# A change to a kernel

A Trainium2 kernel in raw Bass. Each change is traced through the code before it is run; then its result is given, and at the end why.

## The inputs

The reference program's inputs, by name, type and shape:

~~~text
x: float32 [8, 256, 512]
ctx_2048: float32 [8, 256, 512]
mask_BxS2_bk0: bool [8, 256]
L0_xattn_q_w: float32 [512, 512]
L0_xattn_q_b: float32 [512]
L0_xattn_k_w: float32 [512, 512]
L0_xattn_k_b: float32 [512]
L0_xattn_v_w: float32 [512, 512]
L0_xattn_v_b: float32 [512]
L0_xattn_k_img_w: float32 [512, 512]
L0_xattn_k_img_b: float32 [512]
L0_xattn_v_img_w: float32 [512, 512]
L0_xattn_v_img_b: float32 [512]
L0_xattn_o_w: float32 [512, 512]
L0_xattn_o_b: float32 [512]
L0_xattn_norm_q_w: float32 [512]
L0_xattn_norm_k_w: float32 [512]
L0_xattn_norm_k_img_w: float32 [512]
L0_ffn_gate_weight: float32 [64, 512]
L0_ffn_w_gate: float32 [64, 512, 192]
L0_ffn_w_up: float32 [64, 512, 192]
L0_ffn_w_down: float32 [64, 192, 512]
L1_ffn_gate_w: float32 [1408, 512]
L1_ffn_up_w: float32 [1408, 512]
L1_ffn_down_w: float32 [512, 1408]
L1_ffn_gate_s: float32 [1408]
L1_ffn_up_s: float32 [1408]
L1_ffn_down_s: float32 [512]
~~~

## The kernel

This version passes the check below. Parts that the changes do not touch are left out, as marked.

~~~python
from contextlib import ExitStack
import numpy as np
import concourse.bass as bass
from concourse import mybir
F32 = mybir.dt.float32
F32R = mybir.dt.float32r
F16 = mybir.dt.float16
I32 = mybir.dt.int32
U32 = mybir.dt.uint32
U8 = mybir.dt.uint8
ALU = mybir.AluOpType
ACT = mybir.ActivationFunctionType
AX = mybir.AxisListType
P = 128
B, S, D = 8, 256, 512
T = B * S
NT = T // P
TPB = S // P
DC = D // P
NH, HD = 16, 32
HG = P // HD
E, K, I = 64, 8, 192
NBLK = T * K // P + E
GB = 4
# ... lines 25 to 28 left out
F, FC = 1408, 1408 // P
# ... lines 30 to 32 left out
class Steps:
    def __init__(self, nc, ctx, name, names, lag=4):
        self.sem, self.names, self.lag, self.at = ctx.enter_context(nc.semaphore(name)), names, lag, 0
# ... lines 36 to 39 left out
        self.at = (self.at + 1) % len(self.names)
        ins.then_inc(self.sem, 1)
    def value(self, unit, name):
# ... lines 43 to 48 stand in the diff
    def __init__(self, nc, ctx, name, eng=None):
        self.sem, self.n, self.eng = ctx.enter_context(nc.semaphore(name)), 0, eng
    def __call__(self, ins):
# ... lines 52 to 58 stand in the diff
    with ExitStack() as ctx:
        sb = lambda name, shape, dt=F32: ctx.enter_context(nc.sbuf_tensor(name, shape, dt))
        ps = lambda name, shape, dt=F32: ctx.enter_context(nc.psum_tensor(name, shape, dt))
        sem = lambda name: ctx.enter_context(nc.semaphore(name))
        with ExitStack() as arriving:
# ... lines 64 to 71 stand in the diff
        kms, qms, krs, qrs = sb("kms", [P, 2]), sb("qms", [P, 2]), sb("krs", [P, 1]), sb("qrs", [P, 1])
        eps, minus_half, mean_w = sb("rms_eps", [P, 1]), sb("p_minus_half", [P, 1]), sb("mean_w", [P, P])
        pk, pv, pkT, pqT = [ps(n, [P, D]) for n in ("pk", "pv", "pkT", "pqT")]
# ... lines 75 to 77 left out
        s_rows, s_o, s_id, s_mean_w, s_eps, s_apart = sem("p_rows"), sem("p_o"), sem("p_id"), sem("p_mean_w"), sem("p_eps"), sem("p_apart")
        s_high, s_low, s_mean, s_centred, s_qw = sem("p_w_high"), sem("p_w_low"), sem("p_mean"), sem("p_centred"), sem("p_qw")
        peK, peV, peQ = [Steps(nc, ctx, "p_pe" + n, [n]) for n in "kvq"]
        peKT, peQT = [Steps(nc, ctx, "p_pe" + n, [n]) for n in ("kT", "qT")]
        dveC, dveX, dveV = Steps(nc, ctx, "p_dveC", ["low"]), Steps(nc, ctx, "p_dveX", ["low"]), Steps(nc, ctx, "p_dveV", ["vb"])
        dveK, dveQ = Steps(nc, ctx, "p_dveK", ["kb", "kr"]), Steps(nc, ctx, "p_dveQ", ["qb", "qr", "qn"])
        dveS = Steps(nc, ctx, "p_dveS", ["stats", "mv"])
        actC, actX = Steps(nc, ctx, "p_actC", ["high"]), Steps(nc, ctx, "p_actX", ["high"])
        actK, actQ = Steps(nc, ctx, "p_actK", ["sq", "sd", "kn"]), Steps(nc, ctx, "p_actQ", ["sq", "sd"])
        actKT, actQT = Steps(nc, ctx, "p_actKT", ["kT"]), Steps(nc, ctx, "p_actQT", ["qT"])
        poolR = Steps(nc, ctx, "p_poolR", ["var", "rstd"])
        block = ctx.enter_context(nc.Block())
# ... lines 90 to 93 left out
        def _(eng):
            def weights(w):
                for n in range(2):
                    half = slice(n * DC // 2, (n + 1) * DC // 2)
                    eng.dma_start(raw_w[:, w, half, :], wT_in[w][:, half, :]).then_inc(s_w[w][n], 16)
            def context(t):
                peV.wait(eng, t - CBUF, "v")
                eng.dma_start(raw_c[:, t % CBUF, :, :], ctxT_in[t, :, :, :]).then_inc(s_c[t % CBUF], 16)
            def tokens(n):
# ... lines 103 to 109 left out
                eng.dma_start(x_at(n, raw_x, raw_c), xT_in[t, :, :, :]).then_inc(s_xT[t // (NT - 1)], 16)
            def residual(n):
                eng.dma_start(X[:, 4 * n:4 * n + 4, :],
                              x_in.rearrange("(n t p) d -> n p t d", p=P, t=4)[n]).then_inc(s_x[n], 16)
# ... lines 114 to 117 left out
            eng.dma_start(three, rows_in[0:3, :].unsqueeze(0).to_broadcast([P, 3, D])).then_inc(s_rows, 16)
            context(1)
            eng.dma_start(two[:, :, :], rows_in[3:5, :].unsqueeze(0).to_broadcast([P, 2, D])).then_inc(s_rows, 16)
            tokens(0)
            residual(0)
            eng.dma_start(o_row, rows_in[5:6, :].to_broadcast([P, D])).then_inc(s_o, 16)
# ... lines 124 to 131 left out
        @block.gpsimd
        def _(eng):
# ... lines 134 to 136 left out
            eng.memset(mean_w[:, :], 1.0 / D).then_inc(s_mean_w, 1)
            eng.memset(ident[:, :], 0.0).then_inc(s_id, 1)
            eng.wait_ge(s_id, 1)
            eng.affine_select(out=ident[:, :], in_=ident[:, :], compare_op=ALU.not_equal, fill=1.0, base=0,
                              pattern=[[-1, P]], channel_multiplier=1).then_inc(s_id, 1)
            eng.wait_ge(s_eps, 2)
            eng.wait_ge(s_o, 16)
            for t in tiles:
                dveS.wait(eng, t, "mv")
                poolR.done(eng.tensor_scalar_add(rstd[:, t:t + 1], mv[:, t % 2, 1:2], LN_EPS), "var")
                poolR.wait(eng, t, "var")
                poolR.done(eng.tensor_tensor(rstd[:, t:t + 1], rstd[:, t:t + 1], minus_half[:, :], ALU.pow), "rstd")
                eng.tensor_tensor(X[:, t, :], X[:, t, :], o_row, ALU.add)
        @block.tensor
        def _(eng):
            for x in (peK, peV, peQ, peKT, peQT):
                x.start(eng)
            def products(psum, high, low, w, first, ready):
                for c in range(DC):
                    if first:
# ... lines 157 to 163 left out
            def k(t):
                actC.wait(eng, t, "high")
                actK.wait(eng, t - 1, "kn")
# ... lines 167 to 170 left out
            def q(t):
                actX.wait(eng, t, "high")
                dveQ.wait(eng, t - 2, "qn")
                peQ.done(products(pq[t % 2], x_at(t, xh, ch), x_at(t, xl, cl), 0, t == 0, lambda: dveX.wait(eng, t, "low")), "q")
            def turn_k(t):
# ... lines 176 to 188 stand in the diff
                for c in range(DC):
                    eng.wait_ge(s_w[0][c * 2 // DC], 16)
                    m = eng.matmul(pq[1][:, :], mean_w[:, :], raw_w[:, 0, c, :], start=c == 0, stop=c == DC - 1)
                m.then_inc(s_mean, 1)
                eng.wait_ge(s_id, 2)
            for s in range(NT - 1):
                k(s)
                v(s)
                if s == 0:
                    mean()
# ... lines 199 to 214 left out
        def _(eng):
# ... lines 216 to 240 left out
            def k_normed(t):
                deviation(actK, t, dveK, "kb", pk[:, :], kms)
                dveK.wait(eng, t, "kr")
                peKT.wait(eng, t - 1, "kT")
# ... lines 245 to 248 left out
                turned(actQT, t, peQT, "qT", qT, pqT, tile[t])
# ... lines 250 to 279 left out
        def _(eng):
# ... lines 281 to 310 left out
            def q_normed(t):
# ... lines 312 to 314 left out
                peQT.wait(eng, t - 1, "qT")
                dveQ.done(eng.scalar_tensor_tensor(qn, pq[t % 2][:, :], qrs[:, 0:1], w_row, ALU.mult, ALU.mult), "qn")
# ... lines 317 to 328 left out
            for s in range(NT - 1):
# ... lines 330 to 337 left out
                if s == 0:
                    eng.scalar_tensor_tensor(w_row, qn, -HD ** -0.5, w_row, ALU.mult, ALU.mult).then_inc(s_qw, 1)
# ... lines 340 to 359 left out
            q_normed(NT - 2)
            q_scaled(NT - 1)
# ... lines 362 to 368 stand in the diff
    ACT_HEAD = 2
    slots = range(SLOTS + 5)
    with ExitStack() as ctx:
# ... lines 372 to 378 stand in the diff
        pO = [ps(f"pO{j}", [P, S]) for j in range(2)]
        peS, peO = Steps(nc, ctx, "a_peS", ["S"]), Steps(nc, ctx, "a_peO", ["O"])
# ... lines 381 to 383 left out
        actE, actO = Steps(nc, ctx, "a_actE", ["E"]), Steps(nc, ctx, "a_actO", ["O"])
        poolN = Steps(nc, ctx, "a_poolN", ["N0", "N1"])
        zero, s_zero, s_rest = sb("zero", [P, D]), ctx.enter_context(nc.semaphore("a_zero")), ctx.enter_context(nc.semaphore("a_rest"))
        s_words = ctx.enter_context(nc.semaphore("a_words"))
        HIGHS, LOWS = range(8, 8 + DC), range(12, 12 + DC)
        s_wo, s_high = ctx.enter_context(nc.semaphore("a_wo")), ctx.enter_context(nc.semaphore("a_wo_high"))
        block = ctx.enter_context(nc.Block())
        @block.sync
        def _(eng):
            eng.dma_start(Wraw[:, :, :], a["attn_wT"][3]).then_inc(s_wo, 16)
# ... lines 394 to 400 left out
            eng.dma_start(ffn_gu[:, 0:half], a["ffn_gT"].rearrange("p c f -> p (c f)")).then_inc(s_words, 16)
            eng.dma_start(ffn_gu[:, half:2 * half], a["ffn_uT"].rearrange("p c f -> p (c f)")).then_inc(s_words, 16)
            eng.dma_start(ffn_d, a["ffn_dT"].rearrange("p f d -> p (f d)")).then_inc(s_words, 16)
# ... lines 404 to 411 left out
        def _(eng):
            for x in (peS, peT, peO):
                x.start(eng)
            def scores(s):
                u, x, b, g = place_of(s)
                actE.wait(eng, s - 2, "E")
                for h in range(TPB):
                    for i in range(PAIR):
                        rows = bass.ts(x * PAIR + i, HD)
                        m = eng.matmul(pS[s % 2][:, i, h, :], qT[rows, g, b * S + h * P:b * S + (h + 1) * P], kT[rows, g, bass.ts(b, S)],
                                       start=True, stop=True)
                peS.done(m, "S")
            def turn(s):
                u, x, b, g = place_of(s)
                for i in range(PAIR):
                    poolN.wait(eng, s, f"N{i}")
# ... lines 428 to 434 stand in the diff
                actO.wait(eng, u - 2, "O")
                for j in GH:
                    turned(eng, u, j)
                for kt in range(TPB):
                    for j in GH:
                        m = eng.matmul(pO[u % 2][bass.ts(j, HD), :], V[:, b * TPB + kt, g * P + j * HD:g * P + (j + 1) * HD],
                                       probT[:, u % 2, j, kt, :], start=kt == 0, stop=kt == TPB - 1)
# ... lines 442 to 450 left out
        def _(eng):
            for x in (dveM, dveR, dveT):
                x.start(eng)
            for s in slots:
                if s < SLOTS:
                    peS.wait(eng, s, "S")
                    actE.wait(eng, s - BUFS, "E")
                    dveM.done(eng.tensor_reduce(low[:, s % BUFS, :, :], pS[s % 2][:, :, :, :], axis=AX.X, op=ALU.min), "M")
                r = s - 1
                if 0 <= r < SLOTS:
                    actE.wait(eng, r, "E")
                    poolN.wait(eng, r - BUFS, "N1")
# ... lines 463 to 473 left out
        def _(eng):
            for x in (actE, actT, actO):
                x.start(eng)
            for s in slots:
                c = s - TURN
                if 0 <= c < SLOTS and c % PAIRS == ACT_HEAD // PAIR:
                    u, x, b, g = place_of(c)
                    peT.wait(eng, c, f"T{ACT_HEAD % PAIR}")
                    peO.wait(eng, u - 2, "O")
                    actT.done(eng.activation(probT[:, u % 2, ACT_HEAD, :, :], pT[ACT_HEAD % PAIR][:, :, :], ACT.Copy), f"T{ACT_HEAD}")
                if s < SLOTS:
                    dveM.wait(eng, s, "M")
                    peT.wait(eng, s - BUFS, f"T{PAIR - 1}")
                    dveR.wait(eng, s - BUFS, "R")
# ... lines 488 to 492 left out
                if s in HIGHS:
                    eng.wait_ge(s_wo, 16)
                    eng.activation(Wo[0][:, s - HIGHS[0], :], Wraw[:, s - HIGHS[0], :], ACT.Copy).then_inc(s_high, 1)
# ... lines 496 to 500 left out
        def _(eng):
            poolN.start(eng)
            eng.memset(zero[:, :], 0.0).then_inc(s_zero, 1)
            for s in range(SLOTS):
                dveR.wait(eng, s, "R")
                for i in range(PAIR):
                    w = prob[:, s % BUFS, i, :, :]
                    poolN.done(eng.tensor_tensor(w, w, inv[:, s % BUFS, i, :].unsqueeze(2).to_broadcast([P, TPB, S]), ALU.mult), f"N{i}")
                if s in LOWS:
                    c = s - LOWS[0]
                    eng.wait_ge(s_high, c + 1)
                    eng.tensor_tensor(Wo[1][:, c, :], Wraw[:, c, :], Wo[0][:, c, :].bitcast(F32), ALU.subtract)
def by_unit(eng, one, n, unroll, peel):
    assert (n - peel) % unroll == 0 and peel % unroll == 0
    with eng.Fori(0, (n - peel) // unroll) as i:
        for u in range(unroll):
# ... lines 517 to 523 stand in the diff
        sb = lambda name, shape, dt=F32: ctx.enter_context(nc.sbuf_tensor(name, shape, dt))
        ps = lambda name, shape, dt=F32: ctx.enter_context(nc.psum_tensor(name, shape, dt))
# ... lines 526 to 532 stand in the diff
        s_r, s_h, s_half, s_apart = sem("r_r"), [sem(f"r_h{i}") for i in range(HBUF)], sem("r_half"), sem("r_apart")
        peO, peH, peL = Steps(nc, ctx, "r_peO", ["o"]), Steps(nc, ctx, "r_peH", ["hT"]), Steps(nc, ctx, "r_peL", ["l"])
        dveO, dveX = Steps(nc, ctx, "r_dveO", ["oTl"]), Steps(nc, ctx, "r_dveX", ["x", "stats", "mv"])
        dveS = Steps(nc, ctx, "r_dveS", ["shift"])
        dveB = Steps(nc, ctx, "r_dveB", ["l", "top", "rest", "mask", "cum"])
        actO, actH, actT = Steps(nc, ctx, "r_actO", ["oTh"]), Steps(nc, ctx, "r_actH", ["h"]), Steps(nc, ctx, "r_actT", ["hT"])
        pool = Steps(nc, ctx, "r_pool", ["var", "rstd"])
        block = ctx.enter_context(nc.Block())
        @block.sync
        def _(eng):
            eng.dma_start(Wr[:, :, :], a["router_wT"]).then_inc(s_r, 16)
            for t in tiles:
                actH.wait(eng, t, "h")
                eng.dma_start(h_dram[bass.ts(t, P), :], h[:, t % HBUF, :]).then_inc(s_h[t % HBUF], 16)
            for s in s_h:
                eng.wait_ge(s, 16 * NT // HBUF)
# ... lines 549 to 559 left out
        @block.tensor
        def _(eng):
            for x in (peO, peH, peL):
                x.start(eng)
            def project_out(t):
                dveO.wait(eng, t, "oTl")
                dveX.wait(eng, t - 2, "x")
                for c in range(DC):
                    for n, (l, r) in enumerate(THREE):
                        m = eng.matmul(po[t % 2][:, :], oT[l][:, t % 2, c, :], Wo[r][:, c, :],
                                       start=c == 0 and n == 0, stop=c == DC - 1 and n == 2)
                peO.done(m, "o")
            def turn(t):
# ... lines 573 to 579 stand in the diff
                dveB.wait(eng, t - 2, "l")
                for c in range(DC):
                    m = eng.matmul(pl[t % 2][:, :], hT[:, t % 2, c, :], Wr[:, c, :], start=c == 0, stop=c == DC - 1)
# ... lines 583 to 592 left out
        @block.scalar
        def _(eng):
# ... lines 595 to 599 left out
            def norm(t):
                dveS.wait(eng, t, "shift")
                peH.wait(eng, t - HBUF, "hT")
                if t >= HBUF:
                    eng.wait_ge(s_h[t % HBUF], t // HBUF * 16)
                actH.done(eng.activation(h[:, t % HBUF, :], X[:, t, :], ACT.Identity, bias=lnp[:, t % 2, 1:2], scale=lnp[:, t % 2, 0:1]), "h")
            def turned(t):
                peH.wait(eng, t, "hT")
# ... lines 608 to 674 left out
def place(nc, a, W, Wgu, ffn_gu, s_ffn, L, mask16, cum16, m8, slot8, w8, blk_tok, endb, blk_tab, tab_dram):
    ROUND = 1.5 * 2.0 ** 23
    with ExitStack() as ctx:
        sb = lambda name, shape, dt=F32: ctx.enter_context(nc.sbuf_tensor(name, shape, dt))
        ps = lambda name, shape, dt=F32: ctx.enter_context(nc.psum_tensor(name, shape, dt))
        sem = lambda name: ctx.enter_context(nc.semaphore(name))
        before, ones16 = sb("before", [P, P], F16), sb("ones16", [P, P], F16)
# ... lines 682 to 692 left out
        both, part = key, key[:, :, :].bitcast(I32)
# ... lines 694 to 702 left out
        block = ctx.enter_context(nc.Block())
        @block.gpsimd
        def _(eng):
# ... lines 706 to 723 left out
            eng.tensor_tensor(marked[:, :, :], mask16[:, :, :], order[:, :].unsqueeze(1).to_broadcast([P, NT, E]), ALU.mult).then_inc(s_mark, 1)
        @block.tensor
        def _(eng):
            peL.start(eng)
            eng.wait_ge(s_signs, 1)
            eng.matmul(pcnt[:, :], ones16[:, :], cum16[:, NT - 1, :], start=True, stop=True).then_inc(s_count, 1)
# ... lines 730 to 759 left out
        def _(eng):
            for n in range(NWB):
                W.load(eng, n, n, W.s_landing[n])
            eng.dma_start(Wgu[:, :, :, :].rearrange("p n c f -> p (n c f)").bitcast(F32), ffn_gu).then_inc(s_ffn, 16)
# ... lines 764 to 769 left out
            eng.dma_start(blk_tab[0:1, :], tab_dram.rearrange("(o b) v -> o (b v)", o=1)).then_inc(s_tab2, 16)
            eng.wait_ge(s_tab2, 48)
        @block.vector
        def _(eng):
# ... lines 774 to 776 left out
            eng.tensor_tensor(L[:, :, :], L[:, :, :], m8[:, :, 0:1].to_broadcast([P, NT, E]), ALU.subtract).then_inc(s_sub, 1)
# ... lines 778 to 861 left out
class ExpertWeights:
    def __init__(self, nc, ctx, both, a):
        sb = lambda name, shape, dt=F32: ctx.enter_context(nc.sbuf_tensor(name, shape, dt))
        sem = lambda name: both.enter_context(nc.semaphore(name))
# ... lines 866 to 872 left out
    def load(self, eng, n, buf, landing):
        eng.dma_start(self.raw_gu[:, bass.ds(buf * DC, DC), :], self.a["exp_gu"][n]).then_inc(landing, 16)
        eng.dma_start(self.raw_d[:, bass.ds(buf * 2, 2), :], self.a["exp_d"][n]).then_inc(landing, 16)
# ... lines 876 to 903 left out
def each_group(eng, begin, groups, one):
# ... lines 905 to 908 left out
    with eng.Fori(0, (NBLK // GB - least) // four) as n:
        first = eng.snap(n * four + least, min_val=least, max_val=NBLK // GB - four)
        with eng.If(first < groups):
            with eng.Fori(0, four) as j:
                i = eng.snap(first + j, min_val=least, max_val=NBLK // GB - 1)
                with eng.If(i < groups):
                    one(i)
def norm_scales(nc, ctx, name, eng, link, mv, lnp, s_var, s_root):
    link(eng.tensor_scalar_add(mv[:, :, 1], mv[:, :, 1], LN_EPS))
    eng.sem_inc(s_var, 1)
# ... lines 919 to 936 stand in the diff
        px, pg, ph, py = [[ps(f"m_{n}{i}", [P, D]) for i in range(2)] for n in ("x", "g", "h", "y")]
        s_g, s_apart = [sem(f"m_g{u}") for u in range(GB)], sem("m_apart")
        s_y, s_clear = [sem(f"m_y{u}") for u in range(2)], sem("m_clear")
        held = spares[:, :, :].rearrange("p i (n d) -> p (i n) d", d=D)
        rounds = [range(WORDS * r, min(WORDS * (r + 1), FC)) for r in range(len(WORDS_AT))]
        s_words, dveD = [sem(f"m_words{r}") for r in range(len(rounds))], Steps(nc, ctx, "m_dveD", ["words"])
        peX, peG = Steps(nc, ctx, "m_peX", ["xT"]), Steps(nc, ctx, "m_peG", ["g"])
        peH, peY = Steps(nc, ctx, "m_peH", ["hT"]), Steps(nc, ctx, "m_peY", ["y"])
# ... lines 945 to 949 left out
        raw_rows = [W.raw_gu[:, :, :].rearrange("p c f -> p (c f)")[:, bass.ts(n, D)] for n in range(NWB * DC * 2 * I // D)] + [W.raw_d[:, n, :] for n in range(NWB * 2)]
# ... lines 951 to 957 left out
        def begun(eng, b, most=E - NWB):
            return eng.value_load(blk_tab[0:1, bass.ds((b + 2) * 2 + 1, 1)], min_val=0, max_val=most)
        def split_next(eng, e, first, part):
            with eng.If(e > 0):
                n = e + (NWB - 1)
                peY.wait(eng, first - 1, "y")
                part(eng, n, n % NWB)
        @block.sync
        def _(eng):
            def one(b, u):
                e = begun(eng, b)
                actY.wait(eng, b, "y")
                eng.dma_start(y_dram[bass.ts(b, P), :], y[:, u % 2, :]).then_inc(s_y[u % 2], 16)
# ... lines 971 to 989 left out
            for r, chunks in enumerate(rounds):
                if r > 0:
                    dveD.wait(eng, chunks[0] - 1, "words")
                for n, f in enumerate(chunks):
                    eng.dma_start(held[:, n, :], ffn_d[:, bass.ts(f, D)]).then_inc(s_words[r], 16)
# ... lines 995 to 1002 left out
            eng.sem_inc(s_over, 1)
        @block.gpsimd
        def _(eng):
# ... lines 1006 to 1008 left out
            def gather(i, u, half):
                if u == 0:
                    poolI.wait(eng, i, "idx")
                peX.wait(eng, (i - 1) * GB + u, "xT")
                apart(eng, s_apart)
                eng.indirect_dma_start(xg[:, u, :].bitcast(F32), None, h_dram, bass.IndirectOffsetOnAxis(ap=idx[half][:, u:u + 1], axis=0)).then_inc(s_g[u], 16)
# ... lines 1015 to 1031 left out
            with eng.Fori(0, (NBLK // GB - least) // four) as n:
                first = eng.snap(n * four + least, min_val=least, max_val=NBLK // GB - four)
# ... lines 1034 to 1039 left out
            eng.wait_ge(W.s_low_gu, E)
            eng.wait_ge(W.s_low_d, E)
            for k in early:
# ... lines 1043 to 1045 left out
                for i in firsts:
# ... lines 1047 to 1053 left out
                    eng.indirect_dma_start(raw_rows[n % len(raw_rows)], None, y_dram, bass.IndirectOffsetOnAxis(ap=slot8[:, i, k:k + 1], axis=0)).then_inc(s_early[n % AHEAD], 16)
# ... lines 1055 to 1057 left out
        def _(eng):
# ... lines 1059 to 1066 left out
            def needs(b, e):
                return [(sem, eng.snap(value)) for sem, value in ((W.s_low_gu, e + 1), (dveX.sem, dveX.value(b, "xTl")))]
# ... lines 1069 to 1077 left out
            def turn_hidden(b, u):
# ... lines 1079 to 1081 left out
                eng.transpose(ph[par][:, 0:P].bitcast(F32R), hid_r[:, par, 0:P], identr[:, :])
                peH.done(eng.transpose(ph[par][0:IB, P:2 * P].bitcast(F32R), hid_r[:, par, P:I], identr[:, :]), "hT")
            def down(b, u, e, buf):
                par = u % 2
                W.ready_d(eng, e)
                dveT.wait(eng, b, "hTl")
                actY.wait(eng, b - 2, "y")
                (high, low), at = W.d, buf * 2
                for n, (left, right) in enumerate(((hidTm[:, par, 0, :], high[:, at, :]), (hidTm[:, par, 0, :], low[:, at, :]),
                                                   (hidTm[:, par, 1, :], high[:, at + 1, :]), (hidTm[:, par, 1, :], low[:, at + 1, :]),
# ... lines 1092 to 1098 stand in the diff
            e, buf = entry(eng, 0)
            gate_up(0, 0, e, buf, needs(0, e))
# ... lines 1101 to 1125 left out
        def _(eng):
# ... lines 1127 to 1130 left out
            def turned(b, u):
                actX.wait(eng, b, "xTh")
                peG.wait(eng, b - 2, "g")
                dveX.done(eng.tensor_tensor(xT[1][:, u % 2, :, :], px[u % 2][:, :].rearrange("p (c n) -> p c n", c=DC),
                                            xT[0][:, u % 2, :, :].bitcast(F32), ALU.subtract), "xTl")
            def hidden(b, u):
                actS.wait(eng, b, "silu")
                peH.wait(eng, b - 2, "hT")
                dveH.done(eng.tensor_tensor(hid[:, u % 2, :], pg[u % 2][:, I:2 * I], act_g[:, u % 2, :], ALU.mult), "h")
            def lows(b, u):
# ... lines 1141 to 1143 left out
                dveT.done(eng.tensor_tensor(hidTl[:, par, :], ph[par][:, 0:P], hidTm[:, par, 0, :].bitcast(F32), ALU.subtract), "hTc")
                dveT.done(eng.tensor_tensor(hidTm[IB:P, par, 1, :], ph[par][0:IB, P:2 * P], hidTm[0:IB, par, 1, :].bitcast(F32), ALU.subtract), "hTl")
            all_bits = Wgu[:, :, :, :].rearrange("p n c f -> p (n c f)").bitcast(I32)
# ... lines 1147 to 1153 stand in the diff
            dveB.done(eng.memset(low_bits[:, :], 0), "bits")
            dveD.done(eng.memset(held[:, WORDS, :].bitcast(I32), 0), "words")
            eng.wait_ge(s_ffn, 16)
            turned(0, 0)
            turned(1, 1)
            W.low_gu(eng, 1, 1)
            hidden(0, 0)
            W.low_d(eng, 1, 1)
            def one(b, u, before, first):
                turned(b + 2, u + 2)
                if first and u == 0:
                    W.low_gu(eng, 2, 2)
                e = begun(eng, b - 1)
                split_next(eng, before, b - 2, W.low_d)
                split_next(eng, e, b - 1, W.low_gu)
# ... lines 1169 to 1212 left out
        def _(eng):
            for x in (actX, actS, actT, actY):
                x.start(eng)
            def turned(b, u):
                peX.wait(eng, b, "xT")
# ... lines 1218 to 1223 left out
            def highs(b, u):
                peH.wait(eng, b, "hT")
# ... lines 1226 to 1233 left out
            def one(i, u, before, first):
# ... lines 1235 to 1244 left out
                if not (first and u == 0):
                    out(b - 1, (u - 1) % GB, None if first and u < 3 else i * 32 + (u + 1) // 2 * 16)
# ... lines 1247 to 1249 left out
            W.high_gu(eng, 1, 1)
            W.high_d(eng, 1, 1)
            silu(0, 0)
            used = used_groups(eng, endb)
            def group(i, first):
                before = begun(eng, i * GB - 2)
                for u in range(GB):
                    before = one(i, u, before, first)
            group(0, True)
            each_group(eng, 1, used, lambda i: group(i, False))
# ... lines 1260 to 1266 stand in the diff
    ADDS = {0: 2, 1: 3, 2: 2, 3: 1, 4: 1, 8: 1}
    GATHERS = {1: 1, 2: 2, 3: 1, 4: 1, 5: 1, 6: 1, 7: 1}
    GATHERS_2, GATHERS_3 = {0: 2, 1: 2, 2: 2, 3: 1}, {4: 1, 5: 1, 6: 1, 7: 1, 8: 1, 9: 1, 10: 2}
    with ExitStack() as held_here:
        sb = lambda name, shape, dt=F32: held_here.enter_context(nc.sbuf_tensor(name, shape, dt))
        ps = lambda name, shape, dt=F32: held_here.enter_context(nc.psum_tensor(name, shape, dt))
        sem = lambda name: ctx.enter_context(nc.semaphore(name))
        Wdn = sb("ffn_d", [P, FC, D], F32R)
        hT = [sb(f"hT_{h}", [P, FC, S], F32R) for h in ("high", "low")]
        G = sb("G", [P, TPB, K, D])
        memT, mem = sb("memT_sb", [P, DC, S]), sb("mem_sb", [P, TPB, D])
# ... lines 1278 to 1289 stand in the diff
        prT = sb("mpT", [P, TPB, TPB, P])
        gs, us, ds_ = sb("gate_s", [P, FC]), sb("up_s", [P, FC]), sb("down_s", [P, D])
        gl, hid, o = sb("gl", [P, 2, S]), sb("f_hid", [P, 2, S]), sb("f_o", [P, TPB, D])
        ones, minus_half = sb("f_ones", [P, 1]), sb("minus_half", [P, TPB])
        odd_f, odd, exact = o[:, 0, :], sb("odd", [P, 1]), sb("exact", [1, 1], I32)
        px, py = [[ps(f"f_{n}{i}", [P, D]) for i in range(2)] for n in ("x", "y")]
        pgu, psc = [ps(f"f_g{i}", [P, D]) for i in range(GUB)], ps("f_sc", [P, TPB, S])
# ... lines 1297 to 1318 left out
        def _(eng):
# ... lines 1320 to 1323 left out
            def load(b):
                eng.dma_start(mem[:, :, :], a["mem"][:, bass.ts(b, TPB), :]).then_inc(s_mem, 16)
            load_T(0)
            eng.dma_start(open8[:, :, :], a["mask"].unsqueeze(0).to_broadcast([P, B, S])).then_inc(s_m, 16)
            added.wait(eng, 0, f"k{K - 2}_{TPB - 1}")
# ... lines 1329 to 1333 left out
            added.wait(eng, 0, f"k{K - 1}_{TPB - 1}")
            apart(eng, s_apart)
            eng.dma_start(Wdn[:, :, :].rearrange("p f d -> p (f d)").bitcast(F32), ffn_d).then_inc(s_ffn, 16)
# ... lines 1337 to 1339 left out
            def one(b, more, more2, late=0):
# ... lines 1341 to 1344 left out
                for i in TI:
                    dveY.wait(eng, b, f"o{i}")
                    eng.dma_start(out[bass.ts(b * TPB + i, P), :], o[:, i, :]).then_inc(s_o[i], 16)
# ... lines 1348 to 1351 left out
        def _(eng):
# ... lines 1353 to 1355 left out
            def gather(b, which):
                for i, k in which:
# ... lines 1358 to 1361 left out
                    eng.indirect_dma_start(G[:, i, k, :], None, y_dram,
                                           bass.IndirectOffsetOnAxis(ap=slot8[:, t, k:k + 1], axis=0)).then_inc(s_g[i][k], 16)
# ... lines 1364 to 1376 left out
            eng.wait_ge(s_over, 1)
# ... lines 1378 to 1404 left out
        def _(eng):
# ... lines 1406 to 1428 left out
            def turn_probs(b):
                for i in TI:
                    actC.wait(eng, b, f"e{i}")
                    for kt in range(TPB):
                        m = eng.transpose(ppT[:, i, bass.ts(kt, P)].bitcast(F32R), pr_r[:, i, bass.ts(kt, P)], identr[:, :])
                    peC.done(m, f"pT{i}")
            def read(b):
                actC.wait(eng, b, f"pT{TPB - 1}")
                eng.wait_ge(s_mem, (b + 1) * 16)
                for i in TI:
                    for kt in range(TPB):
                        m = eng.matmul(px[i][:, :], prT[:, i, kt, :], mem[:, kt, :], start=kt == 0, stop=kt == TPB - 1)
                    peC.done(m, f"r{i}")
# ... lines 1442 to 1448 stand in the diff
            eng.wait_ge(s_odd, 1)
            eng.matmul(py[0][0:1, 0:1], odd[:, :], ones[:, :], start=True, stop=True).then_inc(s_sum, 1)
# ... lines 1451 to 1473 left out
            def down(b, more, way):
                eng.wait_ge(s_ffn, 32)
# ... lines 1476 to 1504 left out
        @block.vector
        def _(eng):
            for x in (dveA, dveC, dveH, dveY):
# ... lines 1508 to 1514 stand in the diff
                if k > 0:
                    dveA.wait(eng, b, f"k{k - 1}_{i}")
                eng.wait_ge(s_g[i][k], b * 16)
                dveA.done(eng.scalar_tensor_tensor(X[:, t, :], G[:, i, k, :], w8[:, t, k:k + 1], X[:, t, :], ALU.mult, ALU.add), f"k{k}_{i}")
            def moments(b, step, tag, last, written, st, m):
                for i in TI:
# ... lines 1521 to 1523 left out
                    step.done(eng.bn_stats(st[:, i, :], X[:, b * TPB + i, :]), f"st{tag}{i}")
# ... lines 1525 to 1595 left out
            for i in TI:
                added.wait(eng, 0, f"k{K - 1}_{i}")
# ... lines 1598 to 1645 left out
        def _(eng):
            for x in (actC, actG, actH):
                x.start(eng)
            eng.wait_ge(s_over, 1)
# ... lines 1650 to 1665 left out
            def exps(b):
                for i in TI:
                    dveC.wait(eng, b, f"nmax{i}")
                    peC.wait(eng, b - 1, f"pT{i}")
                    dveC.wait(eng, b - 1, f"inv{i}")
                    actC.done(eng.activation(pr[:, i, :], score[:, i, :], ACT.Exp, bias=nmax[:, i, 1:2], accum_out=tot[:, i:i + 1]), f"e{i}")
            def turned_probs(b):
                peC.wait(eng, b, f"pT{TPB - 1}")
# ... lines 1674 to 1710 left out
def build(nc, a, out):
    h_dram = nc.dram_tensor("h_rows", (T, D), F32).ap()
    y_dram = nc.dram_tensor("y_rows", (NBLK * P, D), F32).ap()
    tab_dram = nc.dram_tensor("block_table", (NTAB, 2), I32).ap()
# ... lines 1715 to 1724 stand in the diff
        low_bits = sb("low_bits", [P, D], I32)
# ... lines 1726 to 1735 stand in the diff
        s_over = ctx.enter_context(nc.semaphore("s_over"))
        with ExitStack() as moe:
# ... lines 1738 to 1745 stand in the diff
    tok = f["ctx_2048"].reshape(NT, P, DC, P)
    mem = f["ctx_2048"].reshape(B, S, DC, P)
    down = f["L0_ffn_w_down"]
    gu = np.concatenate([f["L0_ffn_w_gate"], f["L0_ffn_w_up"]], axis=2)
    return {
        "x": f["x"].reshape(T, D),
        "xT": np.ascontiguousarray(f["x"].reshape(NT, P, DC, P).transpose(0, 3, 2, 1)),
        "ctxT": np.ascontiguousarray(tok.transpose(0, 3, 2, 1)),
        "attn_wT": np.stack([chunks(f["L0_xattn_" + n + "_w"].T) for n in ("q", "k_img", "v_img", "o")]),
        "rows": np.stack([f["L0_xattn_" + n] for n in ("norm_k_img_w", "q_b", "k_img_b", "v_img_b", "norm_q_w", "o_b")]),
        "router_wT": chunks(f["L0_ffn_gate_weight"].T),
        "exp_gu": np.ascontiguousarray(gu.reshape(E, DC, P, 2 * I).transpose(0, 2, 1, 3)),
        "exp_d": np.stack([down[:, 0:P], np.concatenate([down[:, P:I]] * 2, axis=1)], axis=2),
# ... lines 1759 to 1778 left out
~~~

## The check

Each version is built for the chip and then run in the instruction-level simulator with its race detector on. The run must end, and the outputs must be finite and agree with the reference within bounds. A version can fail by a data race, a semaphore race, a deadlock, NaN or inf, wrong values, a read of memory that it has not written, or a refusal by the build. The simulator fills memory that was never written with NaN and refuses most reads of bytes that still belong to an earlier tile.

## Change 1, to the kernel above

~~~diff
--- before.py
+++ after.py
@@ -43,6 +43,10 @@
         return (unit + self.lag) * len(self.names) + self.names.index(name) + 1
     def wait(self, eng, unit, name):
         eng.wait_ge(self.sem, self.value(unit, name))
+def two_names(nc, ctx, name, shape):
+    with ExitStack() as first:
+        rows = first.enter_context(nc.sbuf_tensor(name, shape, F32))
+    return rows, ctx.enter_context(nc.sbuf_tensor(name + "_r", shape, F32R))
 def apart(eng, sem):
     eng.sem_inc(sem, 1)
 class Chain:
@@ -52,7 +56,7 @@
         self.n += 1
         ins.then_inc(self.sem, 1)
         self.eng.wait_ge(self.sem, self.n)
-def project(nc, x_in, xT_in, ctxT_in, wT_in, rows_in, X, qT, kT, V, ident, scratch, spare_row):
+def project(nc, x_in, xT_in, ctxT_in, wT_in, rows_in, X, qT, kT, V, ident, identr, scratch, scratch_r, spare_row):
     LAG, TURN = 2, 3
     tiles, CBUF = range(NT), 2
     ORDER = (1, 2, 0)
@@ -64,8 +68,9 @@
             raw_w, raw_c, raw_x = [arriving.enter_context(nc.sbuf_tensor(f"raw_{n}", [P, k, DC, w], F32)) for n, k, w in (("w", 3, D), ("c", CBUF, P), ("x", 1, P))]
         Wl, cl, xl = [sb(f"low_{n}", [P, k, DC, w], F32R) for n, k, w in (("w", 3, D), ("c", CBUF, P), ("x", 1, P))]
         Wh, ch, xh = [sb(f"high_{n}", [P, k, DC, w], F32R) for n, k, w in (("w", 3, D), ("c", CBUF, P), ("x", 1, P))]
-        scratch = scratch[:, :, :].rearrange("p i (n d) -> p (i n) d", d=D)
+        scratch, scratch_r = [x[:, :, :].rearrange("p i (n d) -> p (i n) d", d=D) for x in (scratch, scratch_r)]
         kn, qn, q_row, k_row = [scratch[:, i, :] for i in range(4)]
+        kn_r, qn_r = [scratch_r[:, i, :] for i in range(2)]
         two = sb("two_rows", [P, 2, D])
         v_row, w_row, o_row = two[:, 0, :], two[:, 1, :], spare_row
         stats, mv, rstd = sb("ln1_stats", [P, 2, 6]), sb("ln1_mv", [P, 2, 2]), sb("ln1_scale", [P, NT])
@@ -176,13 +181,13 @@
                 actK.wait(eng, t, "kn")
                 actKT.wait(eng, t - 1, "kT")
                 for c in range(DC):
-                    m = eng.transpose(pkT[:, bass.ts(c, P)], kn[:, bass.ts(c, P)], ident[:, :])
+                    m = eng.transpose(pkT[:, bass.ts(c, P)].bitcast(F32R), kn_r[:, bass.ts(c, P)], identr[:, :])
                 peKT.done(m, "kT")
             def turn_q(t):
                 dveQ.wait(eng, t, "qn")
                 actQT.wait(eng, t - 1, "qT")
                 for c in range(DC):
-                    m = eng.transpose(pqT[:, bass.ts(c, P)], qn[:, bass.ts(c, P)], ident[:, :])
+                    m = eng.transpose(pqT[:, bass.ts(c, P)].bitcast(F32R), qn_r[:, bass.ts(c, P)], identr[:, :])
                 peQT.done(m, "qT")
             def mean():
                 eng.wait_ge(s_mean_w, 1)
@@ -362,7 +367,7 @@
             q_normed(NT - 1)
             v_bias(NT - 1)
     return [s_qw, s_mean, s_centred, s_high, s_low, s_mean_w, s_eps, s_id, s_o, s_rows] + [x.sem for x in (peK, peV, peQ, peKT, peQT, dveC, dveX, dveV, dveK, dveQ, dveS, actC, actX, actK, actQ, actKT, actQT, poolR)]
-def attend(nc, a, used_up, qT, kT, V, Wraw, Wo, ident, y_dram, ffn_gu, ffn_d):
+def attend(nc, a, used_up, qT, kT, V, Wraw, Wo, identr, y_dram, ffn_gu, ffn_d):
     GH, PAIR, UNITS = range(HG), 2, B * DC
     PAIRS = HG // PAIR
     SLOTS, BUFS, TURN = UNITS * PAIRS, 4, 3
@@ -372,7 +377,7 @@
         sb = lambda name, shape, dt=F32: ctx.enter_context(nc.sbuf_tensor(name, shape, dt))
         ps = lambda name, shape, dt=F32: ctx.enter_context(nc.psum_tensor(name, shape, dt))
         low, tot, inv = [sb(n, [P, BUFS, PAIR, TPB]) for n in ("low", "tot", "inv")]
-        prob = sb("prob", [P, BUFS, PAIR, TPB, S])
+        prob, prob_r = two_names(nc, ctx, "prob", [P, BUFS, PAIR, TPB, S])
         probT = sb("probT", [P, 2, HG, TPB, S])
         pS = [ps(f"pS{i}", [P, PAIR, TPB, S]) for i in range(2)]
         pT = [ps(f"pT{j}", [P, TPB, S]) for j in range(PAIR)]
@@ -428,7 +433,7 @@
                     turned(eng, (s - 1) // PAIRS, (s - 1) % PAIRS * PAIR + i)
                     for kt in range(TPB):
                         for h in range(TPB):
-                            m = eng.transpose(pT[i][:, kt, bass.ts(h, P)], prob[:, s % BUFS, i, h, bass.ts(kt, P)], ident[:, :])
+                            m = eng.transpose(pT[i][:, kt, bass.ts(h, P)].bitcast(F32R), prob_r[:, s % BUFS, i, h, bass.ts(kt, P)], identr[:, :])
                     peT.done(m, f"T{i}")
             def products(u):
                 b, g = u // DC, u % DC
@@ -517,7 +522,7 @@
             one(i * unroll + u, u, lambda k: True)
     for t in range(n - peel, n):
         one(t, t % unroll, lambda k, t=t: t + k < n)
-def route(nc, a, h_dram, X, qT, Wo, L, mask16, cum16, m8, ident):
+def route(nc, a, h_dram, X, qT, Wo, L, mask16, cum16, m8, identr):
     tiles, HBUF = range(NT), 4
     THREE = ((0, 0), (0, 1), (1, 0))
     with ExitStack() as ctx:
@@ -526,7 +531,7 @@
         sem = lambda name: ctx.enter_context(nc.semaphore(name))
         Wr = sb("router_w", [P, DC, E])
         oT = [sb(f"oT_{h}", [P, 2, DC, P], F32R) for h in ("high", "low")]
-        h, hT = sb("h", [P, HBUF, D]), sb("hT", [P, 2, DC, P])
+        (h, h_r), hT = two_names(nc, ctx, "h", [P, HBUF, D]), sb("hT", [P, 2, DC, P])
         stats, mv, lnp = sb("ln2_stats", [P, 2, 6]), sb("ln2_mv", [P, 2, 2]), sb("ln2_scale_shift", [P, 2, 2])
         minus_half, rest = sb("r_minus_half", [P, 1]), sb("rest", [P, E])
         po, ph, pl = [ps(f"po{i}", [P, D]) for i in range(2)], [ps(f"ph{i}", [P, D]) for i in range(2)], [ps(f"pl{i}", [P, E]) for i in range(2)]
@@ -573,7 +578,7 @@
                 actH.wait(eng, t, "h")
                 actT.wait(eng, t - 2, "hT")
                 for c in range(DC):
-                    m = eng.transpose(ph[t % 2][:, bass.ts(c, P)], h[:, t % HBUF, bass.ts(c, P)], ident[:, :])
+                    m = eng.transpose(ph[t % 2][:, bass.ts(c, P)].bitcast(F32R), h_r[:, t % HBUF, bass.ts(c, P)], identr[:, :])
                 peH.done(m, "hT")
             def choose(t):
                 actT.wait(eng, t, "hT")
@@ -919,18 +924,13 @@
     eng.wait_ge(s_root, 1)
     link(eng.reciprocal(lnp[:, :, 0], lnp[:, :, 0]))
     link(eng.scalar_tensor_tensor(lnp[:, :, 1], mv[:, :, 0], -1.0, lnp[:, :, 0], ALU.mult, ALU.mult))
-def experts(nc, block, ctx, h_dram, y_dram, W, Wgu, ffn_d, X, slot8, w8, spares, low_bits, s_ffn, s_over, blk_tok, endb, blk_tab, ident):
+def experts(nc, block, ctx, h_dram, y_dram, W, Wgu, ffn_d, X, slot8, w8, spares, low_bits, s_ffn, s_over, blk_tok, endb, blk_tab, identr):
     with ExitStack() as held_here:
         sb = lambda name, shape, dt=F32: held_here.enter_context(nc.sbuf_tensor(name, shape, dt))
         ps = lambda name, shape, dt=F32: held_here.enter_context(nc.psum_tensor(name, shape, dt))
         sem = lambda name: ctx.enter_context(nc.semaphore(name))
         idx = [sb(f"idx{n}", [P, GB], U32) for n in range(2)]
-        def two_names(name, shape):
-            with ExitStack() as first:
-                rows = first.enter_context(nc.sbuf_tensor(name, shape, F32))
-            return rows, sb(name + "_r", shape, F32R)
-        hid, hid_r = two_names("hid", [P, 2, I])
-        identr, s_identr = sb("identr", [P, P], F32R), sem("m_identr")
+        hid, hid_r = two_names(nc, held_here, "hid", [P, 2, I])
         hidTl = sb("hidTl", [P, 2, P], F32R)
         xg, xT = sb("xg", [P, GB, D], F32R), [sb(f"bxT{h}", [P, 2, DC, P], F32R) for h in "hl"]
         act_g, hidTm, y = sb("act_g", [P, 2, I]), sb("hidTm", [P, 2, 2, P], F32R), sb("y", [P, 2, D])
@@ -1092,7 +1092,6 @@
                                                    (hidTl[:, par, :], high[:, at, :]))):
                     m = eng.matmul(py[par][:, :], left, right, start=n == 0, stop=n == 4)
                 peY.done(m, "y")
-            eng.wait_ge(s_identr, 1)
             eng.wait_ge(s_clear, 1)
             turn(0, 0, 1)
             turn(1, 1, 1)
@@ -1147,7 +1146,6 @@
             for i in range(2):
                 last = eng.memset(ph[i][IB:P, P:2 * P], 0.0)
             last.then_inc(s_clear, 1)
-            eng.tensor_copy(identr[:, :], ident[:, :]).then_inc(s_identr, 1)
             poolI.wait(eng, 1, "idx")
             W.low_gu(eng, 0, 0)
             W.low_d(eng, 0, 0)
@@ -1260,7 +1258,7 @@
             last = eng.snap(used * GB - 1, min_val=T * K // P - 1, max_val=NBLK - 1)
             out(last, GB - 1, eng.snap(used * 32, min_val=T * K // P * 8, max_val=NBLK * 8))
         return dveE
-def finish(nc, block, ctx, a, out, y_dram, X, spares, spare, slot8, w8, Wgu, ffn_d, low_bits, s_ffn, s_over, added, ident):
+def finish(nc, block, ctx, a, out, y_dram, X, spares, spare, slot8, w8, Wgu, ffn_d, low_bits, s_ffn, s_over, added, ident, identr):
     TI, fs, GUB = range(TPB), range(FC), 3
     downs = [(i, f) for i in TI for f in fs]
     TURN_AT = FC + 5
@@ -1278,12 +1276,7 @@
         open8, neg, valid = sb("mask_b", [P, B, S], U8), sb("neg", [P, S]), sb("valid", [P, B])
         stats, mv, lnp = sb("n_stats", [P, TPB, 6]), sb("n_mv", [P, TPB, 2]), sb("n_lnp", [P, TPB, 2])
         stats4, mv4, lnp4 = sb("n_stats4", [P, TPB, 6]), sb("n_mv4", [P, TPB, 2]), sb("n_lnp4", [P, TPB, 2])
-        def two_names(name, shape):
-            with ExitStack() as first:
-                rows = first.enter_context(nc.sbuf_tensor(name, shape, F32))
-            return rows, sb(name + "_r", shape, F32R)
-        (xn, xn_r), (pr, pr_r) = two_names("xn", [P, TPB, D]), two_names("mp", [P, TPB, S])
-        identr, s_identr = sb("f_identr", [P, P], F32R), sem("f_identr")
+        (xn, xn_r), (pr, pr_r) = [two_names(nc, held_here, n, [P, TPB, w]) for n, w in (("xn", D), ("mp", S))]
         x3T = spare[1].rearrange("p (i c n) -> p i c n", i=TPB, c=DC)
         x4T = [sb(f"x4T_{h}", [P, DC, S], F32R) for h in ("high", "low")]
         score, nmax, tot, inv = sb("score", [P, TPB, S]), sb("nmax", [P, TPB, 2]), sb("mtot", [P, TPB]), sb("minv", [P, TPB])
@@ -1442,7 +1435,6 @@
             eng.wait_ge(s_over, 1)
             added.wait(eng, 0, f"k{K - 1}_0")
             keep_clock(6)
-            eng.wait_ge(s_identr, 1)
             turn(0, "x3T", "n")
             scores(0)
             keep_clock(3)
@@ -1508,7 +1500,6 @@
                 x.start(eng)
             link = Chain(nc, ctx, "f_link", eng)
             eng.wait_ge(s_over, 1)
-            eng.tensor_copy(identr[:, :], ident[:, :]).then_inc(s_identr, 1)
             link(eng.memset(ones[:, :], 1.0))
             def add_expert(b, i, k):
                 t = b * TPB + i
@@ -1715,10 +1706,10 @@
     ffn_gu, ffn_d = nc.dram_tensor("ffn_gu_words", (P, 2 * DC * F), F32).ap(), nc.dram_tensor("ffn_d_words", (P, FC * D), F32).ap()
     with ExitStack() as ctx:
         sb = lambda name, shape, dt=F32, ctx=ctx: ctx.enter_context(nc.sbuf_tensor(name, shape, dt))
-        X, ident = sb("X", [P, NT, D]), sb("ident", [P, P])
+        X, (ident, identr) = sb("X", [P, NT, D]), two_names(nc, ctx, "ident", [P, P])
         slot8, w8 = sb("slot8", [P, NT, K], U32), sb("w8", [P, NT, K])
         blk_tok, endb, blk_tab = sb("blk_tok", [P, NTAB], U32), sb("endb", [P, E], I32), sb("blk_tab", [1, 2 * NTAB], I32)
-        spares = sb("spares", [P, 2, NT * E])
+        spares, spares_r = two_names(nc, ctx, "spares", [P, 2, NT * E])
         spare = [spares[:, i, :] for i in range(2)]
         L = spare[0].rearrange("p (t e) -> p t e", t=NT)
         mask16, cum16 = [spare[1].bitcast(F16).rearrange("p (n t e) -> p n t e", n=2, t=NT)[:, n, :, :] for n in range(2)]
@@ -1726,10 +1717,10 @@
         m8 = low_bits[:, 0:NT * K].bitcast(F32).rearrange("p (t k) -> p t k", t=NT)
         with ExitStack() as first:
             qT, kT, V = sb("qT", [P, DC, T], ctx=first), sb("kT", [P, DC, T], ctx=first), sb("V", [P, NT, D], ctx=first)
-            used_up = project(nc, a["x"], a["xT"], a["ctxT"], a["attn_wT"], a["rows"], X, qT, kT, V, ident, spares, low_bits[:, :].bitcast(F32))
+            used_up = project(nc, a["x"], a["xT"], a["ctxT"], a["attn_wT"], a["rows"], X, qT, kT, V, ident, identr, spares, spares_r, low_bits[:, :].bitcast(F32))
             Wraw, Wo = sb("wo_raw", [P, DC, D], ctx=first), [sb(f"wo_{h}", [P, DC, D], F32R, ctx=first) for h in ("high", "low")]
-            attend(nc, a, used_up, qT, kT, V, Wraw, Wo, ident, y_dram, ffn_gu, ffn_d)
-            route(nc, a, h_dram, X, qT, Wo, L, mask16, cum16, m8, ident)
+            attend(nc, a, used_up, qT, kT, V, Wraw, Wo, identr, y_dram, ffn_gu, ffn_d)
+            route(nc, a, h_dram, X, qT, Wo, L, mask16, cum16, m8, identr)
         Wgu = sb("ffn_gu", [P, 2, DC, F], F32R)
         s_ffn = ctx.enter_context(nc.semaphore("s_ffn"))
         both = ctx.enter_context(ExitStack())
@@ -1738,8 +1729,8 @@
             W = ExpertWeights(nc, moe, both, a)
             place(nc, a, W, Wgu, ffn_gu, s_ffn, L, mask16, cum16, m8, slot8, w8, blk_tok, endb, blk_tab, tab_dram)
             block = both.enter_context(nc.Block())
-            added = experts(nc, block, both, h_dram, y_dram, W, Wgu, ffn_d, X, slot8, w8, spares, low_bits, s_ffn, s_over, blk_tok, endb, blk_tab, ident)
-        finish(nc, block, both, a, out, y_dram, X, spares, spare, slot8, w8, Wgu, ffn_d, low_bits, s_ffn, s_over, added, ident)
+            added = experts(nc, block, both, h_dram, y_dram, W, Wgu, ffn_d, X, slot8, w8, spares, low_bits, s_ffn, s_over, blk_tok, endb, blk_tab, identr)
+        finish(nc, block, both, a, out, y_dram, X, spares, spare, slot8, w8, Wgu, ffn_d, low_bits, s_ffn, s_over, added, ident, identr)
 def lay_out(i):
     f = {k: np.ascontiguousarray(v) for k, v in i.items()}
     chunks = lambda wT: np.ascontiguousarray(wT.reshape(-1, P, wT.shape[-1]).transpose(1, 0, 2))
~~~

### Trace

1. The hunks, in order.
- Line 43: `two_names(nc, ctx, name, shape)` becomes a global helper: an F32 tensor opened and freed, then an F32R tensor `name + "_r"` opened in `ctx`.
- `project`: new arguments `identr`, `scratch_r`; `kn_r, qn_r` are rows 0 and 1 of `scratch_r`; `turn_k` and `turn_q` transpose F32R into `pkT`, `pqT`.
- `attend`: `prob, prob_r`; the transposes into `pT[i]` read `prob_r` and `identr`.
- `route`: `h, h_r`; the transposes into `ph[t % 2]` read `h_r` and `identr`.
- `experts`: the local helper, the local `identr`, semaphore `m_identr`, its copy and its wait are removed.
- `finish`: the same removal for `f_identr`; it receives `ident` and `identr`.
- `build`: `ident, identr` and `spares, spares_r` come from `two_names`.

2. Do the two names cover the same bytes? `first` closes before `ctx.enter_context(nc.sbuf_tensor(name + "_r", shape, F32R))`, nothing is allocated in between, and both dtypes are 4 bytes with one shape. The helper text equals the removed local one, where `hid` is written by `dveH.done(eng.tensor_tensor(hid[:, u % 2, :], ...` and read as `hid_r[:, par, 0:P]`. That passing read has no printed writer other than the one under `hid`, so the two names address the same bytes. In `build`, `X` is allocated first, then the pair; in `route`, the pair is evaluated before `sb("hT", ...)`. The `_r` tensor holds the space for as long as `ctx` lives, so `ident` and `spares` are not overlaid by later tensors.

3. Who writes `identr` before its first read? The GpSimd stream of `project`: `eng.memset(ident[:, :], 0.0).then_inc(s_id, 1)` gives s_id = 1, the wait follows, then `affine_select(out=ident...).then_inc(s_id, 1)` gives 2. TensorE has `eng.wait_ge(s_id, 2)` as the last line of `mean()`, called at s == 0. The calls of `turn_k` and `turn_q` are in lines 199 to 214, left out, but they stand after `mean()` in the loop text and these transposes read the same bytes as before, under `ident`. The values are 0.0 and 1.0. No printed line writes `ident` again. The read is ordered by s_id = 2.

4. `kn_r`, `qn_r` indices. `spares` is [P, 2, NT * E] with NT = 2048 / 128 = 16 and E = 64, so [P, 2, 1024]. With d = 512, n = 2 and the view is [P, 4, 512]. Rows 0 and 1 are `kn`, `qn` in the F32 view and `kn_r`, `qn_r` in the F32R view. For c = 0..3 the slices are columns 0:128 to 384:512. `pkT` is [P, 512] F32, one 2 KiB bank; the bitcast keeps 4-byte elements, so the output addresses do not move. The waits `actK.wait(eng, t, "kn")`, `actKT.wait(eng, t - 1, "kT")`, `dveQ.wait(eng, t, "qn")`, `actQT.wait(eng, t - 1, "qT")` are unchanged. For `actK` at t = 0 the value is 4·3 + 2 + 1 = 15, at t = 7 it is 36, at t = 15 it is 60, as before. The writer of `qn` waits `peQT.wait(eng, t - 1, "qT")`, which still closes the overwrite, because `peQT.done` stays on the last transpose.

5. Does the second name change which tensor owns the `spares` bytes? `spares` is written under the F32 name in `project` (`kn`, `qn`), later as `L`, `mask16`, `cum16`, `held`, `x3T`. `spares_r` is read only in `turn_k` and `turn_q`, after writes under `kn` and `qn`. This is the pattern of `hid`: write under the freed name after both exist, read under either. `pr` is written by `eng.activation(pr[:, i, :], ...)` and read as `pr_r` in the same way. One new feature is a DMA on a freed name: `three` from `rows_in` (its definition is left out), `held[:, n, :]` as DMA target, `h[:, t % HBUF, :]` as DMA source. These name F32 on both sides, so no cast arises; the Trainium skill, "DMA: Bandwidth & Descriptors", ties casts to a float32r destination, and no new DMA has one. The passing `raw_w`, `raw_c`, `raw_x` are opened under the inner stack `arriving` and are DMA targets later, which is the same use of a closed name.

6. `attend`. Slot s = 0: GpSimd writes `prob[:, 0, i]` and signals `N0`, `N1`; `turn(0)` waits `poolN.wait(eng, s, f"N{i}")` and reads `prob_r[:, 0, i, h, ts(kt, P)]`. s = 5 uses buffer 1; SLOTS = 32·2 = 64, so s = 63 uses buffer 3. The overwrite at s + 4 waits `peT.wait(eng, s - BUFS, f"T{PAIR - 1}")`. `pT[i]` is [P, 2, 256] F32, one bank; each output is 128 columns on 128 partitions. Indices and waits match the old line one for one.

7. `route`. `actH.done(eng.activation(h[:, t % HBUF, :], ...), "h")` writes; `turn(t)` waits `actH.wait(eng, t, "h")`. t = 0, 6, 15 use slots 0, 2, 3 and banks `ph[0]`, `ph[0]`, `ph[1]`. Reuse is held by `peH.wait(eng, t - HBUF, "hT")` and `s_h`. Nothing moved.

8. Operand legality and precision. The form `transpose(psum.bitcast(F32R), x_r, identr)` has input, identity and output all float32r, as in the passing `turn_hidden` and `turn_probs`. The Trainium skill, "PSUM — Partial Sum Buffer", says a transpose writes its input dtype uncast, so the data pass through. New is an identity that is read as float32r but was written as F32, without the `tensor_copy`. The data operands `hid_r` and `pr_r` already have F32 writers through the alias and build; a rule that separates the identity operand is something the Trainium skill does not say. This remains the residual risk of refusal.

9. Removed waits in `experts`. `s_identr` ordered TensorE after the VectorE copy. `eng.wait_ge(s_clear, 1)` stays, and it follows the memsets that stood just before the copy. The VectorE neighbours are `memset(ph...)` in PSUM and `W.low_gu` behind `poolI.wait`; they share no bytes, so the copy served as no spacer. `identr` was written several blocks earlier and TensorE itself waited s_id = 2.

10. Removed waits in `finish`. VectorE issued the copy right after `eng.wait_ge(s_over, 1)`, so `s_identr` implied `s_over`, which TensorE waits on itself: `eng.wait_ge(s_over, 1)`. The memset of `ones` came after the copy and was never covered by it. Removing two 512-byte tensors shifts later allocations; `finish` shares a block with `experts`, and the printed vector, scalar, tensor and gpsimd streams wait on `s_over`. The start of the sync stream (lines 1320 to 1323) is left out. Lines left out in `experts` may name `ident`, which is no longer a parameter; the printed transposes use `identr`, and `finish` keeps `ident`.

11. Space falls by 512 bytes per partition in `experts` and in `finish`, and two semaphores go; no sum is needed.

12. Forecast. No printed line gives an unordered access, an unmet wait or an unwritten read. The riskiest new access is the read of `identr` without its own writer; it is closed by the aliasing in `two_names` and `eng.wait_ge(s_id, 2)`. The possible faults rank as a build refusal over the float32r operands, then a layout shift in `finish`. The version is expected to pass.

Verdict before the run: it passes the check (chance of passing: 82 in 100).

### Result

The version read memory that it had not written, or went out of bounds.

~~~text
RuntimeError: Attempt to read data for sbuf tensor ident_r (id: 8) accessed memory that's potentially conflicting with
  - ident (line 48, 
~~~

## Trying a fix

The message, cut after "line 48,", refuses a read of `ident_r` (id: 8) because its bytes still belong to `ident`. Line 48 of the changed file is `rows = ...` in `two_names`. GpSimd writes the bytes only as `ident`, by `memset` and `affine_select`; `turn_k` and `turn_q` then read them as `identr`. `s_id` orders the accesses but does not change the owner. The line that set this off is `X, (ident, identr) = ...`. The passing `hid_r` and `pr_r` are aliases in the data operand; the passing identity was written under its own name by `tensor_copy`. Likely the identity operand alone is refused. The repair must write `identr` itself before its first read. One copy in `project` serves every phase, and `w8`, [P, 128] and likely idle there, can hold the F32 source.

~~~diff
--- before.py
+++ after.py
@@ -145,4 +145,6 @@
             eng.affine_select(out=ident[:, :], in_=ident[:, :], compare_op=ALU.not_equal, fill=1.0, base=0,
                               pattern=[[-1, P]], channel_multiplier=1).then_inc(s_id, 1)
+            eng.wait_ge(s_id, 2)
+            eng.tensor_copy(identr[:, :], ident[:, :]).then_inc(s_id, 1)
             eng.wait_ge(s_eps, 2)
             eng.wait_ge(s_o, 16)
@@ -196,5 +198,5 @@
                     m = eng.matmul(pq[1][:, :], mean_w[:, :], raw_w[:, 0, c, :], start=c == 0, stop=c == DC - 1)
                 m.then_inc(s_mean, 1)
-                eng.wait_ge(s_id, 2)
+                eng.wait_ge(s_id, 3)
             for s in range(NT - 1):
                 k(s)
@@ -1707,5 +1709,6 @@
     with ExitStack() as ctx:
         sb = lambda name, shape, dt=F32, ctx=ctx: ctx.enter_context(nc.sbuf_tensor(name, shape, dt))
-        X, (ident, identr) = sb("X", [P, NT, D]), two_names(nc, ctx, "ident", [P, P])
+        X, identr = sb("X", [P, NT, D]), sb("identr", [P, P], F32R)
+        ident = identr[:, :].bitcast(F32)
         slot8, w8 = sb("slot8", [P, NT, K], U32), sb("w8", [P, NT, K])
         blk_tok, endb, blk_tab = sb("blk_tok", [P, NTAB], U32), sb("endb", [P, E], I32), sb("blk_tab", [1, 2 * NTAB], I32)
@@ -1718,5 +1721,5 @@
         with ExitStack() as first:
             qT, kT, V = sb("qT", [P, DC, T], ctx=first), sb("kT", [P, DC, T], ctx=first), sb("V", [P, NT, D], ctx=first)
-            used_up = project(nc, a["x"], a["xT"], a["ctxT"], a["attn_wT"], a["rows"], X, qT, kT, V, ident, identr, spares, spares_r, low_bits[:, :].bitcast(F32))
+            used_up = project(nc, a["x"], a["xT"], a["ctxT"], a["attn_wT"], a["rows"], X, qT, kT, V, w8[:, :, :].rearrange("p t k -> p (t k)"), identr, spares, spares_r, low_bits[:, :].bitcast(F32))
             Wraw, Wo = sb("wo_raw", [P, DC, D], ctx=first), [sb(f"wo_{h}", [P, DC, D], F32R, ctx=first) for h in ("high", "low")]
             attend(nc, a, used_up, qT, kT, V, Wraw, Wo, identr, y_dram, ffn_gu, ffn_d)
~~~

`identr` now owns its bytes and is written by the copy; TensorE waits for `s_id` = 3, which only that copy completes. The space total stays as in the failing version, since `w8` lends its 512 bytes and `finish` reads the identity through a bitcast. The chief risk is that `kn_r`, `prob_r` or `h_r` meets the same refusal, hidden so far by `ident_r`; the passing `hid_r` and `pr_r` speak against it, though `prob` is also written by GpSimd. Chance of passing: 60 in 100.

The patched version passed the check.

The run confirms that a separately written `identr` suffices while `kn_r`, `qn_r`, `prob_r` and `h_r` stay aliases. "Still belong" is the check's wording; the message says "potentially conflicting". The patch removes the refused read but gives up the identity's alias: it adds one copy and a wait for it. TensorE reads the same 0.0 and 1.0 as before, so the patch likely only quiets the check. That the repair "must write `identr` itself" goes further than the run: no other repair was tried. The lines of `finish` that use `ident` are left out, so its reads through the bitcast rest on the run alone. The loan of `w8` and the bitcast were not tested alone, and the patched version was not run on a chip.

## Why change 1 failed

The rule comes from the check: most reads of bytes that still belong to an earlier tile are refused, whatever the order of the accesses. Before the change, each float32r identity had bytes of its own, filled by `tensor_copy` and awaited through `s_identr`. Neither run says why the aliases used as data operands are accepted; `ident` is also the only printed alias written by `memset` and `affine_select`, and the runs do not separate that from its use as the identity.

Likely only the checker objects: the bytes hold 0.0 and 1.0 and are ordered by `s_id`.

The trace in hindsight. Step 3 asked who writes `identr`, found only writes under `ident`, and closed with "The read is ordered by s_id = 2". Ordering was never the issue; ownership of the bytes was.

Step 5 took from `hid` the pattern "read under either". It held for `spares_r`, but every passing alias that is printed is a data operand, so it did not cover an identity. Step 8 saw an identity "written as F32, without the `tensor_copy`", but left it as a possible build refusal. Step 9 repeated the error with "`identr` was written several blocks earlier": no printed line of that version writes under that name. Step 12 named this access as the riskiest and wrongly called it closed "by the aliasing in `two_names`".

The printed code gave the sign. `experts` and `finish` each had `two_names` at hand, yet each paid for a separate `identr`, a copy and a semaphore.

The counts of steps 4 and 6 hold: 15, 36, 60 and SLOTS = 64. The other suspicion, a layout shift in `finish`, did not come true: the patched version keeps the removal of the tensors there and passes.

To carry over. When a change reads a tensor under a second name over another tensor's bytes, look for a write under the name that is read; where there is none, the check may refuse the read however well the accesses are ordered. An alias that passes as the data operand of a transpose does not show that one passes as its identity.
